# Seeding the node-pair PSUM accumulators with the gathered correction rows on ScalarE, in place of the VectorE add

A Trainium2 kernel in raw Bass, reviewed for correctness before it was run.

## The reference

~~~python
import numpy as np
import jax
import jax.numpy as jnp
def _softmax(x, axis=-1):
    return jax.nn.softmax(x, axis=axis)
def _gelu(x):
    return jax.nn.gelu(x, approximate=True)
def _silu(x):
    return jax.nn.silu(x)
def _sigmoid(x):
    return jax.nn.sigmoid(x)
def _layernorm(x, axis=-1, eps=1e-05):
    m = jnp.mean(x, axis=axis, keepdims=True)
    v = jnp.var(x, axis=axis, keepdims=True)
    return (x - m) / jnp.sqrt(v + eps)
def _scatter_add(tgt, idx, src, axis=0):
    return tgt.at[idx].add(src)
def _segment_sum(src, seg, n):
    return jax.ops.segment_sum(src, seg, n)
kernel_name = 'mk_gnn_resnorm_d1_gnn_r64_fb4d2c'
def setup_inputs(seed: int=0):
    np.random.seed(seed)
    _w = jnp.asarray
    def _rec_inputs():
        import jax
        import jax.numpy as jnp
        _gk = jax.random.key(seed)
        x = -8.776e-05 + 1 * jax.random.normal(jax.random.fold_in(_gk, 1), (50000, 512), jnp.float32)
        _s = jax.random.randint(jax.random.fold_in(_gk, 2), (6250,), 0, 50000, jnp.int32)
        _d = jax.random.randint(jax.random.fold_in(_gk, 3), (6250,), 0, 50000, jnp.int32)
        _loop = jnp.arange(50000, dtype=jnp.int32)
        src = jnp.concatenate([_s, _d, _loop])
        dst = jnp.concatenate([_d, _s, _loop])
        _o = jnp.argsort(dst, stable=True)
        src = src[_o]
        dst = dst[_o]
        return (x, src, dst)
    x, src, dst = _rec_inputs()
    def _L0_gnn_setup():
        import jax, jax.numpy as jnp
        import numpy as np
        N_NODES = 10000
        N_EDGES = 2500
        D_IN = 512
        D_OUT = 512
        key = jax.random.key(seed)
        k_x, k_e, k_wl, k_wr = jax.random.split(key, 4)
        x = jax.random.normal(k_x, (N_NODES, D_IN), dtype=jnp.float32)
        edge_index = jax.random.randint(k_e, (2, N_EDGES), 0, N_NODES, dtype=jnp.int64)
        scale = 1.0 / np.sqrt(D_IN)
        W_l = jax.random.normal(k_wl, (D_IN, D_OUT), dtype=jnp.float32) * scale
        W_r = jax.random.normal(k_wr, (D_IN, D_OUT), dtype=jnp.float32) * scale
        b = jnp.zeros((D_OUT,), dtype=jnp.float32)
        return {'x': x, 'edge_index': edge_index, 'W_l': W_l, 'W_r': W_r, 'b': b}
    _L0_gnn_all = _L0_gnn_setup()
    _L0_gnn_in = {k: v for k, v in _L0_gnn_all.items() if k in ('W_l', 'W_r', 'b')}
    del _L0_gnn_all
    return {'x': x, 'src': src, 'dst': dst, 'L0_gnn_W_l': _L0_gnn_in['W_l'], 'L0_gnn_W_r': _L0_gnn_in['W_r'], 'L0_gnn_b': _L0_gnn_in['b']}
def reference(x, src, dst, L0_gnn_W_l, L0_gnn_W_r, L0_gnn_b):
    import jax
    import jax.numpy as jnp
    def _L0_gnn_ref(x, edge_index, W_l, W_r, b):
        import jax, jax.numpy as jnp
        import numpy as np
        N_NODES = 10000
        N_EDGES = 2500
        D_IN = 512
        D_OUT = 512
        src = edge_index[0]
        dst = edge_index[1]
        n = x.shape[0]
        msg = x[src]
        agg = jax.ops.segment_sum(msg, dst, num_segments=n)
        deg = jax.ops.segment_sum(jnp.ones((src.shape[0],), x.dtype), dst, num_segments=n)
        mean = agg / jnp.maximum(deg, 1.0)[:, None]
        h = mean @ W_l + b + x @ W_r
        return h * jax.nn.sigmoid(h)
    edge_index = jnp.stack([src, dst])
    x = _layernorm(x + _L0_gnn_ref(x, edge_index, L0_gnn_W_l, L0_gnn_W_r, L0_gnn_b), axis=-1)
    return x
_drawn_inputs = setup_inputs
def setup_inputs(seed=0):
    import zlib
    import numpy as np
    out = dict(_drawn_inputs(seed))
    spreads = {'L0_gnn_b': (0.0, 0.1)}
    factors = {}
    for name, (base, spread) in spreads.items():
        noise = np.random.default_rng([zlib.crc32(name.encode()), seed]).standard_normal(out[name].shape)
        drawn = base * np.exp(spread * noise) if base else spread * noise
        out[name] = jnp.asarray(drawn.astype(out[name].dtype))
    for name, factor in factors.items():
        out[name] = (out[name] * factor).astype(out[name].dtype)
    return out
~~~

## The kernel before

This version passed the check below.

Parts that the change does not touch are left out, as marked.

~~~python
from contextlib import ExitStack
import concourse.bass as bass
from concourse import mybir
def gnn_layer(nc, x, src, dst, w_l, w_r, bias, out):
    f32, f32r, i32 = mybir.dt.float32, mybir.dt.float32r, mybir.dt.int32
    ALU = mybir.AluOpType
    ACT = mybir.ActivationFunctionType
    P = nc.NUM_PARTITIONS
    N, D = x.shape
    E = src.shape[0]
    R = E - N
    K = D // P
    EPS = 1e-5
    EDGE_ROWS, EDGE_TAIL = E // P, E % P
    CH = -(-(EDGE_ROWS + 1) // P)
    FULL = (CH - 1) * P
    COLS = CH * P
    ROW_BITS = P.bit_length() - 1
    BITS = (N - 1).bit_length()
    ET = -(-R // P)
    R_LAST = R - (ET - 1) * P
    NTILES = -(-N // P)
    N_LAST = N - (NTILES - 1) * P
    EARLY = 44
    BASE = EARLY * P
    NP = -(-(NTILES - EARLY) // 2)
    MERGE_ROUND, FIND_ROUND = 4, 8
    SKIP = 1 << 20
# ... lines 29 to 31 left out
    corr = nc.dram_tensor("correction_rows", (ET * P, D), f32, kind="Internal").ap()
    early_product = nc.dram_tensor("early_product", (BASE, D), f32, kind="Internal").ap()
    joined = nc.dram_tensor("joined", (ET * P,), f32, kind="Internal").ap()
    ctx = ExitStack()
    with ctx:
        def sb(name, shape, dt):
            return ctx.enter_context(nc.sbuf_tensor(name, shape, dt))
        def sem(name):
            return ctx.enter_context(nc.semaphore(name))
# ... lines 41 to 51 left out
        X = sb("X", [P, 4, 2, D], f32)
# ... lines 53 to 55 left out
        Z = sb("Z", [P, 4, 2, D], f32)
        O = sb("O", [P, 2, 2, D], f32)
# ... lines 58 to 74 left out
        RUN = P + 2
# ... lines 76 to 109 left out
        pT = [ctx.enter_context(nc.psum_tensor(f"pT{b}", [P, 2, D], f32)) for b in range(2)]
        pH = [ctx.enter_context(nc.psum_tensor(f"pH{b}", [P, 2, D], f32)) for b in range(2)]
        runs_at = D - 2 * RUN
        runs = [pT[b][:].rearrange("p a n -> p (a n)")[:, runs_at:runs_at + K * RUN] for b in range(2)]
        assert K == 4 and runs_at % 2 == 0 and runs_at >= 0
        before_ps = pH[1][:, 1, 0:NTILES]
        t_dst_ps = pH[1][0:ET, 1, 0:P]
        t_before_ps = pH[1][0:ET, 1, P:P + 1]
        carry_ps = pH[1][0:ET, 1, P + 4:P + 5]
        ends_ps = pH[1][0:1, 1, P + 8:P + 8 + 2 * ET]
        rdeg_in_ps = pH[1][:, 1, 3 * P:3 * P + ET]
        pads_zero, edges_in, srcs_in, bias_in, weights_in = sem("pads_zero"), sem("edges_in"), sem("srcs_in"), sem("bias_in"), [sem(f"weights_in{k}") for k in range(K)]
        eye_clear, consts, pos_made = sem("eye_clear"), sem("consts"), sem("pos_made")
# ... lines 123 to 129 left out
        carry_ready, carry_col, t_deg, rdeg_ps, rdeg_ready = (sem("carry_ready"), sem("carry_col"), sem("t_deg"),
                                                             sem("rdeg_ps"), sem("rdeg_ready"))
        idx_ready = sem("idx_ready")
        xs_in = [sem(f"xs_in{b}") for b in range(4)]
        xd_in = [sem(f"xd_in{b}") for b in range(4)]
        list_made, list_stored = sem("list_made"), sem("list_stored")
        row_in = [sem(f"row_in{b}") for b in range(4)]
        diff_made = sem("diff_made")
        mask_clear, mask_made, carried = sem("mask_clear"), sem("mask_made"), sem("carried")
        turned, sums_made, s_hi_made, s_lo_made, c_product, c_made = (sem("turned"), sem("sums_made"),
                                                                     sem("s_hi_made"), sem("s_lo_made"),
                                                                     sem("c_product"), sem("c_made"))
        c_stored = [sem(f"c_stored{b}") for b in range(2)]
        x_in = [sem(f"x_in{b}") for b in range(4)]
        cor_in = [sem(f"cor_in{b}") for b in range(4)]
        transposed, hi_made, lo_made, product, z_made, silu_made = (sem("transposed"), sem("hi_made"), sem("lo_made"),
                                                                   sem("product"), sem("z_made"), sem("silu_made"))
        u_made, stats_made, mv_made, eps_added, rstd_made, shift_made, normed = (
            sem("u_made"), sem("stats_made"), sem("mv_made"), sem("eps_added"), sem("rstd_made"),
            sem("shift_made"), sem("normed"))
        cor_reset = sem("cor_reset")
        stored = [sem(f"stored{b}") for b in range(2)]
        early_x_in = [sem(f"early_x_in{b}") for b in range(2)]
        early_stored = [sem(f"early_stored{b}") for b in range(2)]
        early_transposed, early_hi, early_copied, early_lo, early_done, early_kept = (
            sem("early_transposed"), sem("early_hi"), sem("early_copied"), sem("early_lo"),
            sem("early_done"), sem("early_kept"))
        light_in, light_reset, light_cor_in, light_z, light_silu, light_u = (
            sem("light_in"), sem("light_reset"), sem("light_cor_in"), sem("light_z"),
            sem("light_silu"), sem("light_u_made"))
        light_stats, light_mv, light_eps, light_rstd, light_shift, light_normed, light_stored = (
            sem("light_stats"), sem("light_mv"), sem("light_eps"), sem("light_rstd_made"),
            sem("light_shift"), sem("light_normed"), sem("light_stored"))
        block = ctx.enter_context(nc.Block())
        def fixed(v):
            return isinstance(v, int)
        def wait(eng, s, v):
            if not fixed(v) or v > 0:
                eng.wait_ge(s, v)
        def peeled(first, end, step):
# ... lines 170 to 174 left out
        def light_at(l, step):
            if not fixed(l) or 0 <= l < EARLY:
                step(l)
        def shifted(t, q, u, by, n, step):
            if not fixed(t) or 0 <= t + by < n:
                step(t + by, q + (u + by) // 4, (u + by) % 4)
        def single(t, step):
            step(t, t // 4, t % 4)
        def ring(q, u, n):
            return u % n, q * (4 // n) + u // n
        def pair_shape(j):
            return (1, N_LAST) if fixed(j) and j == NP - 1 else (2, P)
        @block.sync
        def _(sp):
# ... lines 189 to 226 left out
            def store_c(t, q, u):
                b = u % 2
                wait(sp, c_made, t + 1)
                sp.dma_start(corr[bass.ts(t, P), :], c_out[:, b]).then_inc(c_stored[b], 16)
            def load_x(t, q, u):
# ... lines 232 to 239 left out
            def store_out(t, q, u):
                nt, rows = pair_shape(t)
                b = u % 2
                wait(sp, normed, t + 1)
                if nt == 2:
                    sp.dma_start(out[bass.ds(BASE + t * 2 * P, 2 * P), :].rearrange("(a p) n -> p a n", p=P), O[:, b]
# ... lines 246 to 284 left out
        def _(pool):
# ... lines 286 to 318 left out
            def gather(out_, table, idx, rows, bound, s):
                g.indirect_dma_start(out=out_, out_offset=None, in_=table,
                                     in_offset=bass.IndirectOffsetOnAxis(ap=idx, axis=0),
                                     bounds_check=bound, oob_is_err=False).then_inc(s, 16)
            def gather_xd(t, q, u):
                wait(pool, diff_made, t - 3)
# ... lines 325 to 339 left out
            pool.wait_ge(idx_ready, 1)
            def gather_cor(t, q, u):
                nt, rows = pair_shape(t)
                b, used = ring(q, u, 4)
                wait(pool, cor_reset, t + 1)
                for a in range(nt):
                    n = EARLY + 2 * t + a
                    gather(cor[b][0:rows, a], corr, node_idx[0:rows, n:n + 1], rows, ET * P - 1, cor_in[b])
            def gather_light(l):
                wait(pool, light_reset, l + 1)
                gather(l_cor[:], corr, node_idx[:, l:l + 1], P, ET * P - 1, light_cor_in)
            def light_make_rstd(l):
                wait(pool, light_mv, l + 1)
                wait(pool, light_shift, l)
                wait(pool, light_normed, l)
                g.tensor_scalar(l_var_eps[:], l_mv[:, 1:2], EPS, None, ALU.add).then_inc(light_eps, 1)
                pool.wait_ge(light_eps, l + 1)
                g.tensor_tensor(l_rstd[:], l_var_eps[:], minus_half[:, 0:1], ALU.pow).then_inc(light_rstd, 1)
# ... lines 358 to 361 left out
                    light_at(q + 1, gather_light)
            def make_rstd(t, q, u):
                nt, rows = pair_shape(t)
                b = u % 2
                wait(pool, mv_made, 2 * t + 2)
                wait(pool, shift_made, t - 1)
                wait(pool, normed, t - 1)
                g.tensor_scalar(var_eps[0:rows, b, 0:nt], mv[0:rows, b, 0:nt, 1], EPS, None, ALU.add
                                ).then_inc(eps_added, 1)
                pool.wait_ge(eps_added, t + 1)
                g.tensor_tensor(rstd[0:rows, b, 0:nt], var_eps[0:rows, b, 0:nt], minus_half[0:rows, 0:nt], ALU.pow
                                ).then_inc(rstd_made, 1)
            gather_light(0)
            single(0, gather_cor)
            single(1, gather_cor)
            def serve(t, q, u):
                shifted(t, q, u, 2, NP, gather_cor)
                shifted(t, q, u, -2, NP, make_rstd)
                light(q, u)
            peeled(0, NP, serve)
            single(NP - 2, make_rstd)
            single(NP - 1, make_rstd)
            light_tail(light, NP, 4 * EARLY + 4)
        @block.tensor
        def _(pe):
            mm = nc.tensor.matmul
            pe.wait_ge(consts, 5)
            def three(ps, hi, lo, w_hi, w_lo, arriving=None):
                terms = [(a, w, k) for k in range(K) for a, w in ((hi, w_hi), (hi, w_lo), (lo, w_hi))]
                for n, (a, w, k) in enumerate(terms):
                    if arriving and n % 3 == 0:
                        pe.wait_ge(arriving, k + 1)
                    last = mm(ps, a[:, k], w[:, k], start=(n == 0), stop=(n == len(terms) - 1))
                return last
            def transpose_early(t, q, u):
                b, used = ring(q, u, 2)
                pe.wait_ge(early_x_in[b], 16 * (used + 1))
                wait(pe, early_copied, t - 1)
                for k in range(K):
                    last = nc.tensor.transpose(pT[b][:, 0, k * P:(k + 1) * P], e_x[b][:, k * P:(k + 1) * P], eye)
                last.then_inc(early_transposed, 1)
            def early_tile(t, q, u):
                shifted(t, q, u, 1, EARLY, transpose_early)
                b = u % 2
                wait(pe, early_hi, t + 1)
                wait(pe, early_lo, t + 1)
                wait(pe, early_kept, t - 1)
                three(pH[0][:, b, :], x_hi[b][:, 0], x_lo[b][:, 0], ws_hi, ws_lo,
                      ws_split if fixed(t) and t == 0 else None).then_inc(early_done, 1)
            single(0, transpose_early)
            peeled(0, 8, early_tile)
            peeled(8, 4 * MERGE_ROUND, early_tile)
            def merge(bank, rows):
                for c in range(CH):
                    mm(bank[:, c * P:(c + 1) * P], rows[:, c, P:2 * P], eye, start=(c == 0), stop=False)
                for c in range(CH):
                    lo = 1 if c == 0 else 0
                    last = mm(bank[:, c * P - 1 + lo:(c + 1) * P - 1], rows[:, c, 0:P],
                              eye[:, lo:P], start=False, stop=(c == CH - 1))
                return last
            for a in range(2):
                pe.wait_ge(rows_moved, a + 1)
                merge(pH[1][:, a, :], rowed_f[:, a * CH:(a + 1) * CH]).then_inc(merged, 1)
            peeled(4 * MERGE_ROUND, 4 * FIND_ROUND, early_tile)
            pe.wait_ge(dst_found, 1)
            nc.tensor.transpose(t_dst_ps, dst_f[:, 1:1 + ET], eye)
            mm(t_before_ps, dst_f[:, 0:ET], eye[:, P - 1:P], start=True, stop=True).then_inc(t_ready, 1)
            single(4 * FIND_ROUND, early_tile)
            pe.wait_ge(t_scanned, 1)
            mm(ends_ps[:, 0:ET], t_run[0:ET, P - 1:P], eye[0:ET, 0:ET], start=True, stop=True)
            mm(ends_ps[:, ET:2 * ET], t_whole[0:ET, P - 1:P], eye[0:ET, 0:ET], start=True, stop=True
               ).then_inc(ends_ready, 1)
            single(4 * FIND_ROUND + 1, early_tile)
            pe.wait_ge(carry_ready, 1)
            mm(carry_ps, row_ends[0:1, 2, 0:ET], ones[0:1, 0:1], start=True, stop=True
               ).then_inc(carry_col, 1)
            peeled(4 * FIND_ROUND + 2, 4 * FIND_ROUND + 4, early_tile)
# ... lines 439 to 441 left out
            pe.wait_ge(loops_moved, 1)
            merge(pH[1][:, 0, :], loops_f).then_inc(loops_merged, 1)
            peeled(4 * FIND_ROUND + 5, 4 * FIND_ROUND + 8, early_tile)
            def turn(t, q, u):
                b = u % 2
                wait(pe, diff_made, t + 1)
                if fixed(t) and t < 2:
                    pe.wait_ge(early_copied, EARLY - 1 + t)
                wait(pe, sums_made, t - 1)
                for k in range(K):
                    last = nc.tensor.transpose(runs[b][:, k * RUN + 2:(k + 1) * RUN], diff[b][:, k * P:(k + 1) * P],
                                               eye)
                last.then_inc(turned, 1)
            peeled(4 * FIND_ROUND + 8, EARLY - 1, early_tile)
            single(0, turn)
# ... lines 457 to 459 left out
            pe.wait_ge(upto_ready, 1)
            mm(before_ps, eye3[:, P - 1:2 * P - 1], upto[:, 1:1 + NTILES], start=True, stop=False)
            mm(before_ps, eye3[:, 2 * P - 1:3 * P - 1], upto[:, 0:NTILES], start=False, stop=True
               ).then_inc(before_ready, 1)
            pe.wait_ge(early_kept, EARLY - 1)
            pe.wait_ge(wl_split, K)
            def transpose_x(t, q, u):
                nt, rows = pair_shape(t)
                b, used = ring(q, u, 4)
                pe.wait_ge(x_in[b], 16 * (used + 1))
                if fixed(t) and t < 2:
                    pe.wait_ge(sums_made, ET - 1 + t)
                wait(pe, lo_made, t - 1)
                for a in range(nt):
                    for k in range(K):
                        last = nc.tensor.transpose(pT[u % 2][:, a, k * P:k * P + rows],
                                                   X[0:rows, b, a, k * P:(k + 1) * P], eye[0:rows, 0:rows])
                last.then_inc(transposed, 1)
            def edge_tile(t, q, u):
                shifted(t, q, u, 2, ET, turn)
                if fixed(t) and t == ET - 1:
                    single(0, transpose_x)
                b = u % 2
                wait(pe, s_hi_made, t + 1)
                wait(pe, s_lo_made, t + 1)
                wait(pe, c_made, t - 1)
                three(pH[b][:, 0, :], s_hi[b], s_lo[b], wl_hi, wl_lo).then_inc(c_product, 1)
            peeled(0, ET, edge_tile)
            pe.wait_ge(early_kept, EARLY)
            def node_pair(t, q, u):
                shifted(t, q, u, 1, NP, transpose_x)
                nt, rows = pair_shape(t)
                b = u % 2
                wait(pe, hi_made, t + 1)
                wait(pe, lo_made, t + 1)
                if fixed(t) and t < 2:
                    pe.wait_ge(c_made, ET - 1 + t)
                wait(pe, z_made, t - 1)
                for a in range(nt):
                    last = three(pH[b][0:rows, a, :], x_hi[b][:, a, :, 0:rows], x_lo[b][:, a, :, 0:rows],
                                 ws_hi, ws_lo)
                last.then_inc(product, 1)
            peeled(0, NP, node_pair)
        @block.scalar
        def _(act):
            a_ = nc.scalar.activation
            act.wait_ge(pads_zero, 2)
            for tile, first in ((e_dst, 0), (e_next, 1)):
                act.dma_start(tile[:, 0:CH - 1], dst[first:first + FULL * P].rearrange("(c p j) -> p c j", p=P, j=P)
                             ).then_inc(edges_in, 16)
                rows = EDGE_ROWS - FULL
                act.dma_start(tile[0:rows, CH - 1], dst[first + FULL * P:first + EDGE_ROWS * P]
                             .rearrange("(p j) -> p j", j=P)).then_inc(edges_in, 16)
                tail = EDGE_TAIL - first
                act.dma_start(tile[rows:rows + 1, CH - 1, 0:tail], dst[first + EDGE_ROWS * P:E]
                             .rearrange("(p j) -> p j", p=1)).then_inc(edges_in, 16)
            act.preload_act_table_set("silu_and_others")
            def round_early(t, q, u):
                b = u % 2
                wait(act, early_transposed, t + 1)
                wait(act, early_done, t - 1)
                a_(x_hi[b][:, 0], pT[b][:, 0, :].rearrange("p (k r) -> p k r", k=K), ACT.Copy).then_inc(early_hi, 1)
                wait(act, early_lo, t - 1)
                a_(e_t[b][:], pT[b][:, 0, :], ACT.Copy).then_inc(early_copied, 1)
            def keep_early(t, q, u):
                b, used = ring(q, u, 2)
                wait(act, early_done, t + 1)
                wait(act, early_stored[b], 16 * used)
                a_(e_out[b][:], pH[0][:, b, :], ACT.Copy).then_inc(early_kept, 1)
            def early_tile(t, q, u):
                shifted(t, q, u, 1, EARLY, round_early)
                shifted(t, q, u, -1, EARLY, keep_early)
            single(0, round_early)
            for k in range(K):
                act.wait_ge(w_summed, k + 1)
                a_(ws_hi[:, k], w_sum[:, k], ACT.Copy).then_inc(ws_rounded, 1)
            single(0, early_tile)
            a_(wl_hi[:], wl_raw[:], ACT.Copy).then_inc(wl_rounded, 1)
            peeled(1, 8, early_tile)
            peeled(8, EARLY - 4, early_tile)
            def round_sums(t, q, u):
                b = u % 2
                wait(act, sums_made, t + 1)
                wait(act, c_product, t - 1)
                a_(s_hi[b][:], sums[:, b, :, 2:], ACT.Copy).then_inc(s_hi_made, 1)
            def expand_mask(t, q, u):
                b = u % 2
                r, used = ring(q, u, 4)
                act.wait_ge(row_in[r], 16 * (used + 1))
                wait(act, sums_made, t - 1)
                a_(mask[:, b, :, 2:], join_row[:, r:r + 1].to_broadcast([P, K, P]), ACT.Copy).then_inc(mask_made, 1)
            def carry(t, q, u):
                b = u % 2
                start = runs[b].rearrange("p (k c) -> p k c", k=K)[:, :, 0:2]
                wait(act, turned, t + 1)
                wait(act, sums_made, t)
                if fixed(t) and t == 0:
                    a_(start, zeros[:, 0:2 * K].rearrange("p (k c) -> p k c", k=K), ACT.Copy).then_inc(carried, 1)
                else:
                    a_(start, sums[:, 1 - b, :, P:RUN], ACT.Copy).then_inc(carried, 1)
            def reset_cor(t, q, u):
                wait(act, z_made, t - 3)
                a_(cor[u][:], bias_rows[:].rearrange("p (a n) -> p a n", a=1).to_broadcast([P, 2, D]), ACT.Copy
                   ).then_inc(cor_reset, 1)
            def reset_light(l):
                wait(act, light_z, l)
                a_(l_cor[:], bias_rows[:], ACT.Copy).then_inc(light_reset, 1)
            peeled(EARLY - 4, EARLY, early_tile)
            act.wait_ge(mask_clear, 1)
            act.wait_ge(consts, 5)
            single(0, expand_mask)
            single(1, expand_mask)
            single(0, carry)
            single(0, round_sums)
            single(1, carry)
            single(EARLY - 1, keep_early)
            single(2, expand_mask)
            act.wait_ge(bias_in, 16)
            act.wait_ge(early_lo, EARLY)
            def edge_tile(t, q, u):
                shifted(t, q, u, 1, ET, round_sums)
                shifted(t, q, u, 2, ET, carry)
                shifted(t, q, u, 3, ET, expand_mask)
                if fixed(t) and t == ET - 5:
                    act.wait_ge(idx_ready, 1)
                    reset_light(0)
                    single(0, reset_cor)
                    single(1, reset_cor)
            peeled(0, ET, edge_tile)
            def round_x(t, q, u):
                nt, rows = pair_shape(t)
                b = u % 2
                wait(act, transposed, t + 1)
                wait(act, product, t - 1)
                a_(x_hi[b][:, 0:nt, :, 0:rows],
                   pT[b][:, 0:nt].rearrange("p a (k r) -> p a k r", k=K)[:, :, :, 0:rows], ACT.Copy).then_inc(hi_made, 1)
            def normalise(t, q, u):
                nt, rows = pair_shape(t)
                b, used = ring(q, u, 2)
                wait(act, shift_made, t + 1)
                wait(act, stored[b], 16 * used)
                for a in range(nt):
                    last = a_(O[0:rows, b, a], Z[0:rows, u % 4, a], ACT.Identity, scale=rstd[0:rows, b, a:a + 1],
                              bias=shift[0:rows, b, a:a + 1])
                last.then_inc(normed, 1)
            def silu(t, q, u):
                nt, rows = pair_shape(t)
                b = u % 4
                wait(act, z_made, t + 1)
                a_(Z[0:rows, b, 0:nt], Z[0:rows, b, 0:nt], ACT.Silu).then_inc(silu_made, 1)
            def light_make_silu(l):
                wait(act, light_z, l + 1)
                a_(l_z[:], l_z[:], ACT.Silu).then_inc(light_silu, 1)
            def light_normalise(l):
                wait(act, light_shift, l + 1)
                wait(act, light_stored, 16 * l)
                a_(l_o[:], l_u[:], ACT.Identity, scale=l_rstd[:, 0:1], bias=l_shift[:, 0:1]).then_inc(light_normed, 1)
            def light(q, u):
                if u == 1:
                    light_at(q - 1, light_normalise)
                if u == 2:
                    light_at(q, light_make_silu)
                    light_at(q + 1, reset_light)
            single(0, round_x)
            def node_pair(t, q, u):
                shifted(t, q, u, 2, NP, reset_cor)
                shifted(t, q, u, 1, NP, round_x)
                shifted(t, q, u, -1, NP, silu)
                light(q, u)
                shifted(t, q, u, -3, NP, normalise)
            peeled(0, NP, node_pair)
            single(NP - 3, normalise)
            single(NP - 1, silu)
            light_tail(light, NP, 4 * EARLY)
            single(NP - 2, normalise)
            single(NP - 1, normalise)
            light_tail(light, 4 * EARLY, 4 * EARLY + 4)
        @block.vector
        def _(dve):
            v = nc.vector
            done = [0]
            def then(ins):
                done[0] += 1
                ins.then_inc(dve_step, 1)
                dve.wait_ge(dve_step, done[0])
            def sum_weights(k):
                dve.wait_ge(weights_in[k], 32)
                v.tensor_tensor(w_sum[:, k], wl_raw[:, k], wr_raw[:, k], ALU.add).then_inc(w_summed, 1)
            sum_weights(0)
            for k in range(K):
                if k + 1 < K:
                    sum_weights(k + 1)
                dve.wait_ge(ws_rounded, k + 1)
                v.tensor_tensor(ws_lo[:, k], w_sum[:, k], ws_hi[:, k].bitcast(f32), ALU.subtract).then_inc(ws_split, 1)
            def mark(ins):
                done[0] += 1
                ins.then_inc(dve_step, 1)
            def find_mask(mask, in_, k, lo, hi):
                then(v.tensor_scalar(mask[:, :, lo:hi], in_[:, :, lo:hi], 31 - k, 31,
                                     ALU.logical_shift_left, ALU.arith_shift_right))
            def stay(out_, in_, mask, lo, hi):
                mark(v.scalar_tensor_tensor(out_[:, :, lo:hi], mask[:, :, lo:hi], -1, in_[:, :, lo:hi],
                                            ALU.bitwise_xor, ALU.bitwise_and))
            def go(out_, in_, mask, step, lo, hi):
                to = max(lo - step, 0)
                mark(v.copy_predicated(out_[:, :, to:hi - step], mask[:, :, to + step:hi], in_[:, :, to + step:hi]))
            def settle():
                dve.wait_ge(dve_step, done[0])
            def two(tile):
                return [tile[:, a:a + 1] for a in range(2)]
            def move_edges(halves_out, halves_in, mask, k, step, lo, hi):
                find_mask(mask, halves_in[0], k, lo, hi)
                for o, i in zip(halves_out, halves_in):
# ... lines 673 to 677 left out
            def row_halves(b):
                return [rowed[b][:, 0:CH], rowed[b][:, CH:2 * CH]]
            def move_loops(out_, in_, mask, k, step, lo, hi):
                find_mask(mask, in_, k, lo, hi)
                stay(out_, in_, mask, lo, hi)
# ... lines 683 to 741 left out
            v.tensor_tensor_scan(row_ends[0:1, 2, 1:ET], row_ends[0:1, 1, 0:ET - 1], row_ends[0:1, 0, 0:ET - 1], 0.0,
                                 ALU.mult, ALU.add).then_inc(carry_ready, 1)
            loop_row(4)
            dve.wait_ge(carry_col, 1)
# ... lines 746 to 756 left out
            def subtract(t, q, u):
                b = u % 2
                r, used = ring(q, u, 4)
                dve.wait_ge(xs_in[r], 16 * (used + 1))
                dve.wait_ge(xd_in[r], 16 * (used + 1))
                wait(dve, turned, t - 1)
                v.tensor_tensor(diff[b][:], xs[r][:], xd[r][:], ALU.subtract).then_inc(diff_made, 1)
            def scan(t, q, u):
# ... lines 765 to 770 left out
                v.tensor_tensor_scan(sums[:, b].rearrange("p k c -> p (k c)"), mask[:, b].rearrange("p k c -> p (k c)"),
                                     runs[b], 0.0, ALU.mult, ALU.add).then_inc(sums_made, 1)
            def split_sums(t, q, u):
                b = u % 2
                wait(dve, s_hi_made, t + 1)
                wait(dve, c_product, t - 1)
                v.tensor_tensor(s_lo[b][:], sums[:, b, :, 2:], s_hi[b][:].bitcast(f32), ALU.subtract).then_inc(s_lo_made, 1)
            def finish(t, q, u):
                b, used = ring(q, u, 2)
                wait(dve, c_product, t + 1)
                wait(dve, c_stored[b], 16 * used)
                v.scalar_tensor_tensor(c_out[:, b], pH[b][:, 0, :], rdeg[:, bass.ds(t, 1)], bias_rows[:],
                                       ALU.mult, ALU.add).then_inc(c_made, 1)
            def find_nodes():
                dve.wait_ge(before_ready, 1)
                then(v.tensor_tensor(none, upto[:, 1:1 + NTILES], before_ps, ALU.subtract))
                then(v.tensor_scalar(none, none, 0.0, float(SKIP), ALU.is_equal, ALU.mult))
                v.memset(node_idx[:, NTILES:NTILES + 1], SKIP)
                v.scalar_tensor_tensor(node_idx[:, 0:NTILES], upto[:, 1:1 + NTILES], -1.0, none, ALU.add, ALU.add
                                       ).then_inc(idx_ready, 1)
            single(0, subtract)
            single(1, subtract)
            dve.wait_ge(loops_merged, 1)
            then(v.tensor_copy(loop_col[0], pH[1][:, 0]))
            loop_cols(0, col_bits - 3)
            single(0, scan)
# ... lines 797 to 801 left out
            def edge_tile(t, q, u):
                shifted(t, q, u, -1, ET, finish)
                shifted(t, q, u, 1, ET, scan)
                shifted(t, q, u, 3, ET, subtract)
                shifted(t, q, u, 1, ET, split_sums)
                if fixed(t) and t == 2:
                    find_nodes()
            peeled(0, ET, edge_tile)
            def split_x(t, q, u):
                nt, rows = pair_shape(t)
                b = u % 2
                wait(dve, hi_made, t + 1)
                v.tensor_tensor(x_lo[b][:, 0:nt, :, 0:rows],
                                pT[b][:, 0:nt].rearrange("p a (k r) -> p a k r", k=K)[:, :, :, 0:rows],
                                x_hi[b][:, 0:nt, :, 0:rows].bitcast(f32), ALU.subtract).then_inc(lo_made, 1)
            def add_cor(t, q, u):
                nt, rows = pair_shape(t)
                b, used = ring(q, u, 4)
                wait(dve, product, t + 1)
                if nt == 2:
                    dve.wait_ge(cor_in[b], 32 * (used + 1))
                else:
                    dve.wait_ge(cor_in[b], 32 * used + 16)
                wait(dve, normed, t - 3)
                v.tensor_tensor(Z[0:rows, b, 0:nt], pH[u % 2][0:rows, 0:nt], cor[b][0:rows, 0:nt], ALU.add
                                ).then_inc(z_made, 1)
            def residual(t, q, u):
                nt, rows = pair_shape(t)
                b = u % 4
                wait(dve, silu_made, t + 1)
                v.tensor_tensor(Z[0:rows, b, 0:nt], Z[0:rows, b, 0:nt], X[0:rows, b, 0:nt], ALU.add
                                ).then_inc(u_made, 1)
            def moments(t, q, u):
                nt, rows = pair_shape(t)
                wait(dve, u_made, t + 1)
                wait(dve, rstd_made, t - 1)
                for a in range(nt):
                    v.bn_stats(stats[0:rows, u % 2, a], Z[0:rows, u % 4, a]).then_inc(stats_made, 1)
                wait(dve, stats_made, 2 * t + nt)
                for a in range(nt):
                    v.bn_aggr(mv[0:rows, u % 2, a], stats[0:rows, u % 2, a]).then_inc(mv_made, 3 - nt)
            def make_shift(t, q, u):
                nt, rows = pair_shape(t)
                b = u % 2
                wait(dve, rstd_made, t + 1)
                wait(dve, normed, t - 1)
                v.scalar_tensor_tensor(shift[0:rows, b, 0:nt], mv[0:rows, b, 0:nt, 0], -1.0, rstd[0:rows, b, 0:nt],
                                       ALU.mult, ALU.mult).then_inc(shift_made, 1)
            def light_add(l):
                dve.wait_ge(light_in, 32 * (l + 1))
                dve.wait_ge(light_cor_in, 16 * (l + 1))
                v.tensor_tensor(l_z[:], l_h[:], l_cor[:], ALU.add).then_inc(light_z, 1)
            def light_residual(l):
                wait(dve, light_silu, l + 1)
                wait(dve, light_normed, l)
                v.tensor_tensor(l_u[:], l_z[:], l_x[:], ALU.add).then_inc(light_u, 1)
            def light_moments(l):
                wait(dve, light_u, l + 1)
# ... lines 860 to 865 left out
                wait(dve, light_normed, l)
                v.scalar_tensor_tensor(l_shift[:], l_mv[:, 0:1], -1.0, l_rstd[:], ALU.mult, ALU.mult
                                       ).then_inc(light_shift, 1)
            def light(q, u):
                if u == 0:
                    light_at(q - 1, light_make_shift)
                if u == 1:
                    light_at(q, light_add)
                if u == 2:
                    light_at(q, light_residual)
                if u == 3:
                    light_at(q, light_moments)
            single(0, split_x)
            single(ET - 1, finish)
            def node_pair(t, q, u):
                shifted(t, q, u, -1, NP, add_cor)
                shifted(t, q, u, -2, NP, moments)
                shifted(t, q, u, 1, NP, split_x)
                shifted(t, q, u, -1, NP, residual)
                shifted(t, q, u, -2, NP, make_shift)
                light(q, u)
            peeled(0, NP, node_pair)
            single(NP - 1, add_cor)
            single(NP - 2, moments)
            single(NP - 1, residual)
            single(NP - 2, make_shift)
            single(NP - 1, moments)
            light_tail(light, NP, 4 * EARLY)
            single(NP - 1, make_shift)
            light_tail(light, 4 * EARLY, 4 * EARLY + 4)
_INS = ["x", "src", "dst", "L0_gnn_W_l", "L0_gnn_W_r", "L0_gnn_b"]
def kernel(**inputs):
    import numpy as _np
    import concourse.bacc as _bacc
    from concourse import mybir as _mybir
    from concourse.bass_utils import run_bass_kernel_spmd as _run
    nc = _bacc.Bacc("TRN2", target_bir_lowering=False, num_devices=1)
    arrays, args = {}, []
    for name in _INS:
        a = _np.ascontiguousarray(inputs[name])
        arrays[f"in_{name}"] = a
        args.append(nc.dram_tensor(f"in_{name}", a.shape, _mybir.dt.from_np(a.dtype), kind="ExternalInput").ap())
    shape = tuple(inputs["x"].shape)
    args.append(nc.dram_tensor("out_0", shape, _mybir.dt.float32, kind="ExternalOutput").ap())
# ... lines 910 to 913 left out
~~~

## The change

The node phase used to add the gathered correction rows to the matmul result on VectorE before SiLU. This version has ScalarE copy the correction into the `pH` banks first, and lets the node matmuls accumulate onto it with no `start`. One opening matmul sets the written-bits of the bank that earlier partial writes left uncertain. SiLU then reads PSUM directly, which drops a VectorE pass and the `z_made` semaphore, and the correction gathers run one pair further ahead.

~~~diff
--- before.py
+++ after.py
@@ -141,13 +141,14 @@
                                                                      sem("c_product"), sem("c_made"))
         c_stored = [sem(f"c_stored{b}") for b in range(2)]
         x_in = [sem(f"x_in{b}") for b in range(4)]
         cor_in = [sem(f"cor_in{b}") for b in range(4)]
-        transposed, hi_made, lo_made, product, z_made, silu_made = (sem("transposed"), sem("hi_made"), sem("lo_made"),
-                                                                   sem("product"), sem("z_made"), sem("silu_made"))
+        transposed, hi_made, lo_made, product, silu_made = (sem("transposed"), sem("hi_made"), sem("lo_made"),
+                                                                   sem("product"), sem("silu_made"))
         u_made, stats_made, mv_made, eps_added, rstd_made, shift_made, normed = (
             sem("u_made"), sem("stats_made"), sem("mv_made"), sem("eps_added"), sem("rstd_made"),
             sem("shift_made"), sem("normed"))
+        seeded, banks_open = sem("seeded"), sem("banks_open")
         cor_reset = sem("cor_reset")
         stored = [sem(f"stored{b}") for b in range(2)]
         early_x_in = [sem(f"early_x_in{b}") for b in range(2)]
         early_stored = [sem(f"early_stored{b}") for b in range(2)]
@@ -373,10 +374,11 @@
                                 ).then_inc(rstd_made, 1)
             gather_light(0)
             single(0, gather_cor)
             single(1, gather_cor)
+            single(2, gather_cor)
             def serve(t, q, u):
-                shifted(t, q, u, 2, NP, gather_cor)
+                shifted(t, q, u, 3, NP, gather_cor)
                 shifted(t, q, u, -2, NP, make_rstd)
                 light(q, u)
             peeled(0, NP, serve)
             single(NP - 2, make_rstd)
@@ -385,14 +387,15 @@
         @block.tensor
         def _(pe):
             mm = nc.tensor.matmul
             pe.wait_ge(consts, 5)
-            def three(ps, hi, lo, w_hi, w_lo, arriving=None):
+            def three(ps, hi, lo, w_hi, w_lo, arriving=None, seeded=False):
                 terms = [(a, w, k) for k in range(K) for a, w in ((hi, w_hi), (hi, w_lo), (lo, w_hi))]
                 for n, (a, w, k) in enumerate(terms):
                     if arriving and n % 3 == 0:
                         pe.wait_ge(arriving, k + 1)
-                    last = mm(ps, a[:, k], w[:, k], start=(n == 0), stop=(n == len(terms) - 1))
+                    last = mm(ps, a[:, k], w[:, k], start=(n == 0 and not seeded), stop=(n == len(terms) - 1),
+                              skip_group_check=seeded)
                 return last
             def transpose_early(t, q, u):
                 b, used = ring(q, u, 2)
                 pe.wait_ge(early_x_in[b], 16 * (used + 1))
@@ -485,20 +488,19 @@
                 wait(pe, c_made, t - 1)
                 three(pH[b][:, 0, :], s_hi[b], s_lo[b], wl_hi, wl_lo).then_inc(c_product, 1)
             peeled(0, ET, edge_tile)
             pe.wait_ge(early_kept, EARLY)
+            mm(pH[1][:, 1, :], s_hi[1][:, 0], wl_hi[:, 0], start=True, stop=True).then_inc(banks_open, 1)
             def node_pair(t, q, u):
                 shifted(t, q, u, 1, NP, transpose_x)
                 nt, rows = pair_shape(t)
                 b = u % 2
                 wait(pe, hi_made, t + 1)
                 wait(pe, lo_made, t + 1)
-                if fixed(t) and t < 2:
-                    pe.wait_ge(c_made, ET - 1 + t)
-                wait(pe, z_made, t - 1)
+                pe.wait_ge(seeded, t + 1)
                 for a in range(nt):
                     last = three(pH[b][0:rows, a, :], x_hi[b][:, a, :, 0:rows], x_lo[b][:, a, :, 0:rows],
-                                 ws_hi, ws_lo)
+                                 ws_hi, ws_lo, seeded=True)
                 last.then_inc(product, 1)
             peeled(0, NP, node_pair)
         @block.scalar
         def _(act):
@@ -557,9 +559,8 @@
                     a_(start, zeros[:, 0:2 * K].rearrange("p (k c) -> p k c", k=K), ACT.Copy).then_inc(carried, 1)
                 else:
                     a_(start, sums[:, 1 - b, :, P:RUN], ACT.Copy).then_inc(carried, 1)
             def reset_cor(t, q, u):
-                wait(act, z_made, t - 3)
                 a_(cor[u][:], bias_rows[:].rearrange("p (a n) -> p a n", a=1).to_broadcast([P, 2, D]), ACT.Copy
                    ).then_inc(cor_reset, 1)
             def reset_light(l):
                 wait(act, light_z, l)
@@ -584,8 +585,9 @@
                     act.wait_ge(idx_ready, 1)
                     reset_light(0)
                     single(0, reset_cor)
                     single(1, reset_cor)
+                    single(2, reset_cor)
             peeled(0, ET, edge_tile)
             def round_x(t, q, u):
                 nt, rows = pair_shape(t)
                 b = u % 2
@@ -601,13 +603,24 @@
                 for a in range(nt):
                     last = a_(O[0:rows, b, a], Z[0:rows, u % 4, a], ACT.Identity, scale=rstd[0:rows, b, a:a + 1],
                               bias=shift[0:rows, b, a:a + 1])
                 last.then_inc(normed, 1)
+            def seed(t, q, u):
+                nt, rows = pair_shape(t)
+                b, used = ring(q, u, 4)
+                if t < 2:
+                    act.wait_ge(c_made, ET - 1 + t)
+                    act.wait_ge(banks_open, 1)
+                if nt == 2:
+                    act.wait_ge(cor_in[b], 32 * (used + 1))
+                else:
+                    act.wait_ge(cor_in[b], 32 * used + 16)
+                a_(pH[u % 2][0:rows, 0:nt], cor[b][0:rows, 0:nt], ACT.Copy).then_inc(seeded, 1)
             def silu(t, q, u):
                 nt, rows = pair_shape(t)
                 b = u % 4
-                wait(act, z_made, t + 1)
-                a_(Z[0:rows, b, 0:nt], Z[0:rows, b, 0:nt], ACT.Silu).then_inc(silu_made, 1)
+                wait(act, product, t + 1)
+                a_(Z[0:rows, b, 0:nt], pH[u % 2][0:rows, 0:nt], ACT.Silu).then_inc(silu_made, 1)
             def light_make_silu(l):
                 wait(act, light_z, l + 1)
                 a_(l_z[:], l_z[:], ACT.Silu).then_inc(light_silu, 1)
             def light_normalise(l):
@@ -620,12 +633,14 @@
                 if u == 2:
                     light_at(q, light_make_silu)
                     light_at(q + 1, reset_light)
             single(0, round_x)
+            single(0, seed)
             def node_pair(t, q, u):
-                shifted(t, q, u, 2, NP, reset_cor)
+                shifted(t, q, u, -1, NP, silu)
+                shifted(t, q, u, 1, NP, seed)
                 shifted(t, q, u, 1, NP, round_x)
-                shifted(t, q, u, -1, NP, silu)
+                shifted(t, q, u, 3, NP, reset_cor)
                 light(q, u)
                 shifted(t, q, u, -3, NP, normalise)
             peeled(0, NP, node_pair)
             single(NP - 3, normalise)
@@ -813,19 +828,8 @@
                 wait(dve, hi_made, t + 1)
                 v.tensor_tensor(x_lo[b][:, 0:nt, :, 0:rows],
                                 pT[b][:, 0:nt].rearrange("p a (k r) -> p a k r", k=K)[:, :, :, 0:rows],
                                 x_hi[b][:, 0:nt, :, 0:rows].bitcast(f32), ALU.subtract).then_inc(lo_made, 1)
-            def add_cor(t, q, u):
-                nt, rows = pair_shape(t)
-                b, used = ring(q, u, 4)
-                wait(dve, product, t + 1)
-                if nt == 2:
-                    dve.wait_ge(cor_in[b], 32 * (used + 1))
-                else:
-                    dve.wait_ge(cor_in[b], 32 * used + 16)
-                wait(dve, normed, t - 3)
-                v.tensor_tensor(Z[0:rows, b, 0:nt], pH[u % 2][0:rows, 0:nt], cor[b][0:rows, 0:nt], ALU.add
-                                ).then_inc(z_made, 1)
             def residual(t, q, u):
                 nt, rows = pair_shape(t)
                 b = u % 4
                 wait(dve, silu_made, t + 1)
@@ -877,16 +881,14 @@
                     light_at(q, light_moments)
             single(0, split_x)
             single(ET - 1, finish)
             def node_pair(t, q, u):
-                shifted(t, q, u, -1, NP, add_cor)
                 shifted(t, q, u, -2, NP, moments)
                 shifted(t, q, u, 1, NP, split_x)
                 shifted(t, q, u, -1, NP, residual)
                 shifted(t, q, u, -2, NP, make_shift)
                 light(q, u)
             peeled(0, NP, node_pair)
-            single(NP - 1, add_cor)
             single(NP - 2, moments)
             single(NP - 1, residual)
             single(NP - 2, make_shift)
             single(NP - 1, moments)
~~~

## The check

The check is the build for the chip, then a run in the instruction-level simulator with its race detector on. The run must end, and the outputs must be finite and agree with the reference within bounds. The ways it can end:

A. it passes
B. a data race: two accesses to the same memory (SBUF, PSUM or DRAM) that nothing orders, a PSUM bank conflict among them
C. a semaphore race: a wait that different increments can meet, or an increment or clear that is not ordered with a wait and can change what the wait sees
D. deadlock or hang: instructions wait on each other for ever, whether the build finds the cycle, the simulator stops, or the run times out
E. NaN or inf turns up in an output or on the way
F. wrong values: finite, but they differ from the reference by more than the check allows
G. a read of memory that was never written or still holds another tile's data, or an access out of bounds
H. the build refuses the kernel: no space, an operand or instruction that the hardware rules do not allow, or a check of the builder such as low-precision accumulation
I. the chip stops the program with an error

## The review, before the run

Sizes: N = 50000, E = 62500, R = 12500, so ET = 98, NTILES = 391 and NP = 174. The last pair is one tile of 80 rows.

**Written-bits.** The seed survives only if the bits are set when the first `start=False` matmul lands. The Trainium skill ("PSUM — Partial Sum Buffer") says ScalarE writes leave the bits alone.
- `pH[0][:, 0]` and `pH[1][:, 0]` are covered by full 512-column edge products. `pH[0][:, 1]` is covered by early tiles.
- `pH[1][:, 1]` held `before_ps`, and is opened by the new `mm(pH[1][:, 1, :], ..., start=True, stop=True)`.
- No later matmul sets `start` in these banks. Safe.

**Opening matmul.** `s_hi[1]` was last written for edge tile 97, for which PE waited. `find_nodes` finished reading `before_ps` at tile 2, ahead of later `s_lo_made` increments. Safe.

**Seed, product, SiLU.** `seeded` orders ScalarE before PE, and `product` orders PE before SiLU. `silu(t-1)` precedes `seed(t+1)` in ScalarE's stream, and both use the same banks. ScalarE and PE work on opposite `pH` halves, so there is no bank conflict.

**Same-engine reuse.** Three reuses now rest on ScalarE program order alone:
- `seed` writes after `silu` has read the bank.
- `silu` writes `Z` after `normalise(t-4)` has read it.
- `reset_cor` writes after `seed(t-4)` has read `cor`.

All three are write-after-read on one in-order queue. VectorE's accesses to the old `Z` are closed by the `shift_made` wait in `normalise`. A strict detector could object, but this is the lesser worry.

**Correction counts.** There are two gathers of 16 per pair and one on the last pair. The waits `32 * (used + 1)` and `32 * used + 16` match. Resets 0, 1 and 2 come early, and both sides then shift by 3. No cycle appears among ScalarE, Pool, PE and VectorE.

**Startup guard in `seed`: the least trusted place.** The code reads
`if t < 2:`
`act.wait_ge(c_made, ET - 1 + t)`.
Every other such guard in the file is `if fixed(t) and t < 2`. `fixed` tests `isinstance(v, int)`, and `wait`, `shifted` and `pair_shape` all allow a `t` that is not an int. So `peeled`, whose body is not printed, may run its middle trips in a hardware loop with a runtime expression for `t`. In such a body `shifted(t, q, u, 1, NP, seed)` would pass an expression.

A comparison of a runtime value builds a condition object; it does not evaluate to a Python bool. Unless that object defines its truth otherwise, Python's `if` takes the branch, and the wait is emitted in the loop body for every trip.

`c_made` is incremented only by `finish`, once per edge tile, so it ends at 98. Seeds 0 and 1 need 97 and 98, which is right. A looped seed index of 5 would need 102, and any index from 2 up needs at least 99. None of these can arrive.

ScalarE would then stop before `seeded`. PE would stop at `wait(pe, hi_made, t + 1)`, the later SiLUs would never run, and VectorE would stop in `split_x`. Pool would stop waiting for `cor_reset`, and SP for `u_made`. `banks_open` is harmless there, because it stays at 1.

If the condition object refuses conversion to bool, the same line fails while the kernel is being built. The change passes only if the comparison comes out false.

**Other checks.**
- The `seeded` parameter of `three` shadows the semaphore only inside `three`.
- No visible line still uses `z_made`.
- Shapes agree for the 80-row tail: `pH[1][0:80, 0:1]` against `cor[1][0:80, 0:1]`.
- Adding the correction first only reorders an fp32 sum, so the numerics are fine.
- The operands of every new instruction are in legal memories.

Chances: A 10%, B 9%, C 1%, D 59%, E 1%, F 3%, G 1%, H 15%, I 1%.

Forecast: D.

## The result

The version failed with a data race.

~~~text
RaceCondition: Single-core race (core 0)
WRITE(pH0) without proper synchronization with prior op READ(pH0) which is Activation instruction #447, but this WRITE is only synchronized with Activation instructions through #443.
Prior Instruction I-15798 : ACT Activation wait:S[product]>=1 out=[dt.float32@Z_set:[[4096, 128], [1, 1024]]] in=[dt.float32@pH0_set:[[1024, 128], [1, 1024]], 0, 1, 0] func=ActivationFunctionType.Silu  update:S[silu_made]++1
Current Instruction I-15800 : ACT Activation wait:S[cor_in2]>=32 out=[dt.float32@pH0_set:[[1024, 128], [1, 1024]]] in=[dt.float32@cor2_set:[[1024, 128], [1, 1024]], 0, 1, 0] func=ActivationFunctionType.Copy  update:S[seeded]++1
~~~

## The repair

A later version passed the same check. Against the failing version:

~~~diff
--- before.py
+++ after.py
@@ -554,18 +554,19 @@
                 b = u % 2
                 start = runs[b].rearrange("p (k c) -> p k c", k=K)[:, :, 0:2]
                 wait(act, turned, t + 1)
                 wait(act, sums_made, t)
                 if fixed(t) and t == 0:
                     a_(start, zeros[:, 0:2 * K].rearrange("p (k c) -> p k c", k=K), ACT.Copy).then_inc(carried, 1)
                 else:
                     a_(start, sums[:, 1 - b, :, P:RUN], ACT.Copy).then_inc(carried, 1)
             def reset_cor(t, q, u):
+                wait(act, seeded, t - 3)
                 a_(cor[u][:], bias_rows[:].rearrange("p (a n) -> p a n", a=1).to_broadcast([P, 2, D]), ACT.Copy
                    ).then_inc(cor_reset, 1)
             def reset_light(l):
                 wait(act, light_z, l)
                 a_(l_cor[:], bias_rows[:], ACT.Copy).then_inc(light_reset, 1)
             peeled(EARLY - 4, EARLY, early_tile)
             act.wait_ge(mask_clear, 1)
             act.wait_ge(consts, 5)
             single(0, expand_mask)
@@ -601,50 +602,52 @@
                 wait(act, shift_made, t + 1)
                 wait(act, stored[b], 16 * used)
                 for a in range(nt):
                     last = a_(O[0:rows, b, a], Z[0:rows, u % 4, a], ACT.Identity, scale=rstd[0:rows, b, a:a + 1],
                               bias=shift[0:rows, b, a:a + 1])
                 last.then_inc(normed, 1)
             def seed(t, q, u):
                 nt, rows = pair_shape(t)
                 b, used = ring(q, u, 4)
+                wait(act, silu_made, t - 1)
                 if t < 2:
                     act.wait_ge(c_made, ET - 1 + t)
                     act.wait_ge(banks_open, 1)
                 if nt == 2:
                     act.wait_ge(cor_in[b], 32 * (used + 1))
                 else:
                     act.wait_ge(cor_in[b], 32 * used + 16)
                 a_(pH[u % 2][0:rows, 0:nt], cor[b][0:rows, 0:nt], ACT.Copy).then_inc(seeded, 1)
             def silu(t, q, u):
                 nt, rows = pair_shape(t)
                 b = u % 4
                 wait(act, product, t + 1)
+                wait(act, normed, t - 3)
                 a_(Z[0:rows, b, 0:nt], pH[u % 2][0:rows, 0:nt], ACT.Silu).then_inc(silu_made, 1)
             def light_make_silu(l):
                 wait(act, light_z, l + 1)
                 a_(l_z[:], l_z[:], ACT.Silu).then_inc(light_silu, 1)
             def light_normalise(l):
                 wait(act, light_shift, l + 1)
                 wait(act, light_stored, 16 * l)
                 a_(l_o[:], l_u[:], ACT.Identity, scale=l_rstd[:, 0:1], bias=l_shift[:, 0:1]).then_inc(light_normed, 1)
             def light(q, u):
                 if u == 1:
                     light_at(q - 1, light_normalise)
                 if u == 2:
                     light_at(q, light_make_silu)
                     light_at(q + 1, reset_light)
             single(0, round_x)
             single(0, seed)
             def node_pair(t, q, u):
                 shifted(t, q, u, -1, NP, silu)
+                shifted(t, q, u, 1, NP, round_x)
                 shifted(t, q, u, 1, NP, seed)
-                shifted(t, q, u, 1, NP, round_x)
                 shifted(t, q, u, 3, NP, reset_cor)
                 light(q, u)
                 shifted(t, q, u, -3, NP, normalise)
             peeled(0, NP, node_pair)
             single(NP - 3, normalise)
             single(NP - 1, silu)
             light_tail(light, NP, 4 * EARLY)
             single(NP - 2, normalise)
             single(NP - 1, normalise)
~~~

## Which parts matter

Each of these was run through the same check:

- only the part of the repair at lines 563 to 563 (from `a_(cor[u][:], bias_rows[:].rearrange("p (a n) -> p a n", a=1).to_broad`) of the failing version: failed with a data race, as before
- only the part of the repair at lines 610 to 610 (from `if t < 2:`) of the failing version: passed the check
- only the part of the repair at lines 622 to 622 (from `a_(Z[0:rows, b, 0:nt], pH[u % 2][0:rows, 0:nt], ACT.Silu).then_inc(sil`) of the failing version: failed with a data race, as before
- only the part of the repair at lines 640 to 641 (from `shifted(t, q, u, 1, NP, seed)`) of the failing version: failed with a data race, as before

## Why

**The fault.** Two ScalarE instructions use the same `pH` bank, and no semaphore orders the second after the first. `silu` now reads PSUM:

`a_(Z[0:rows, b, 0:nt], pH[u % 2][0:rows, 0:nt], ACT.Silu).then_inc(silu_made, 1)`

`seed` then overwrites that bank two pairs later:

`a_(pH[u % 2][0:rows, 0:nt], cor[b][0:rows, 0:nt], ACT.Copy).then_inc(seeded, 1)`

Before the change VectorE's `add_cor` read `pH` and PE wrote it, with `z_made` between them. The change moved the read and the new write onto one engine and dropped `z_made`. In `seed` the remaining waits are `cor_in[b]` and, for the first two pairs, `c_made` and `banks_open`. None of them follows from `silu(t-2)` finishing.

**How the message comes about.** The prior instruction waits for `S[product]>=1`, so it is `silu(0)`, since `silu` waits for `product` at `t + 1`. The current one waits for `S[cor_in2]>=32` and writes `pH0`. Slot 2, first use, is `seed(2)`. Both belong to `node_pair(1)`, where `shifted(t, q, u, -1, NP, silu)` is followed by `shifted(t, q, u, 1, NP, seed)`.

ScalarE's order up to there is `seed(0)`, `seed(1)`, `round_x(1)`, `reset_cor(3)`, `silu(0)`, `seed(2)`. With `silu(0)` as #447 and activations numbered one by one, `seed(0)` is #443. That fits "only synchronized with Activation instructions through #443". `silu(0)` waited for `product`, PE waited for `seeded` at 1 before that product, and `seed(0)` supplied it. The `cor_in` wait reaches back only to ScalarE work issued before `seed(0)`. Nothing reaches #447.

**What removes it.** The added line in `seed` is `wait(act, silu_made, t - 1)`. For `seed(2)` it asks for `silu_made` of 1, which `silu(0)` raises when it completes. In general it asks for `silu(t-2)`, the last reader of that bank. `seed(0)` and `seed(1)` need no such wait. `silu(t-2)` stands before `seed(t)` in ScalarE's stream, so the wait cannot block itself. This part alone passed. It is a real ordering of read before write, not a way around the checker.

**What does not remove it.** Each of the other three parts, run alone, failed with a data race as before.
- `wait(act, seeded, t - 3)` in `reset_cor` is skipped for `reset_cor(3)`, and the next reset comes after `seed(2)`.
- `wait(act, normed, t - 3)` in `silu` orders the reuse of `Z`, not of `pH`.
- Putting `round_x` ahead of `seed` adds only `round_x`'s waits. `round_x(2)` needs `product` of 1, which leads back to `seed(0)`, not to `silu(0)`.

The reuse of `cor` was already ordered in the failing version. `reset_cor(t)` follows `silu(t-4)`, whose `product` wait implies that `seed(t-4)` finished. The reuse of `Z` has no such chain that could be found in the printed lines, which leave out much of SP's stream. With the new wait, `seed(t)` is ordered after `silu(t-2)` and, if completion counts are taken in order as the message's "through #443" suggests, after `normalise(t-5)` before it. That would cover the next `silu`'s write of `Z`.

**Not settled.** The run stopped at its first report, so whether `Z` would also have been reported is unknown. The body of `peeled` is not printed, so what `if t < 2` meets in a looped trip is unknown. The line stands unchanged in passing versions, so it does not hang them.

## On a chip

Harm on a chip is not shown: both instructions sit on ScalarE's strict FIFO queue, and they walk the same addresses in the same order. The Trainium skill ("ScalarE: Activation LUTs") gives one element per cycle and an overlap of about 93 ns between back-to-back ACTIVATEs, which suggests that the later write trails the earlier read, though no page measures this case. The skill's measured same-engine hazard ("VectorE: DVE Perf Modes") is read-after-write, not this write-after-read.

## The review in hindsight

The review found the exact pair and then dismissed it: "`seed` writes after `silu` has read the bank", closed with "All three are write-after-read on one in-order queue" and "this is the lesser worry". It gave B 9%. What went unchecked was whether this check accepts program order on one engine as an order.

The code itself argues against that. On Pool, `make_rstd` waits for its own previous instruction with `pool.wait_ge(eps_added, t + 1)`. On VectorE, `then` and `settle` wait for `dve_step` after VectorE's own work. These are mostly read-after-write, but they show the kernel waiting for an engine's own earlier work there instead of leaning on queue order. The old `pH` hand-over also had its `z_made` wait, and its replacement for the new reader had none. Looking in `seed` for any wait that needs `silu(t-2)` to have finished would have found nothing.

The forecast of D rested on "Python's `if` takes the branch", an assumption about a runtime comparison in a loop whose helper `peeled` is left out. The line `if t < 2:` stays in the repaired version and in the one-part version that passed, so it does not hang. Of the three reuses in the list, the `cor` one was safe through `product` and `seeded`, a chain the review did not trace.

## What to carry to other kernels

When a change moves a consumer onto the engine that will next overwrite its input, the cross-engine semaphore that ordered the reuse often disappears with it. For each buffer, name the last reader before the next write and look for a wait that the reader's completion satisfies, even when both run on one engine. Here the check did not take ScalarE's queue order as enough: it counted how far the engine had been synchronised, #443 against the needed #447. Listing such a reuse and calling it ordered by program order leaves it open.
